# A change to a kernel

A Trainium2 kernel in raw Bass. Each change is traced through the code before it is run; then its result is given, and at the end why.

## The inputs

From the reference program:

~~~python
kernel_name = 'mk_lm_tower_d1_tok_ids512_r4_a945ba'
~~~

The reference program's inputs, by name, type and shape:

~~~text
x: int32 [16, 128]
mask_BS_f1_0: float32 [16, 128]
fside_BS_emb: float32 [16, 128]
L0_tok_pos: float32 [128, 128]
L0_tok_g1: float32 [128]
L0_tok_b1: float32 [128]
L0_tok_conv_w: float32 [3, 128, 256]
L0_tok_conv_b: float32 [256]
L0_tok_g2: float32 [128]
L0_tok_b2: float32 [128]
L0_attn_Wq: float32 [128, 128]
L0_attn_Wk: float32 [128, 128]
L0_attn_Wv: float32 [128, 128]
L0_ffn_Wr: float32 [128, 16]
L0_ffn_br: float32 [16]
L0_ffn_W1: float32 [16, 128, 256]
L0_ffn_b1: float32 [16, 256]
L0_ffn_W2: float32 [16, 256, 128]
L0_ffn_b2: float32 [16, 128]
~~~

## The kernel

This version passes the check below. Parts that the changes do not touch are left out, as marked.

~~~python
from contextlib import ExitStack
import concourse.bass as bass
from concourse import mybir
F32 = mybir.dt.float32
BF16 = mybir.dt.bfloat16
I32 = mybir.dt.int32
U32 = mybir.dt.uint32
ALU = mybir.AluOpType
ACT = mybir.ActivationFunctionType
AX_X = mybir.AxisListType.X
P = 128
LN_EPS = 1e-5
Q_THRESH = K_THRESH = 0.25
V_THRESH = 0.3
MASK_THRESH = 0.1
TOPK_FLOOR = 1e-9
TOPK = 2
RSQRT_SEED = float(0x5F3759DF)
ROW = 136
ROW_PLACE, ROW_FIRST = 128, 129
def tower_kernel(nc, x, emb, pos, g1, b1, conv_w, conv_b, g2, b2, Wq, Wk, Wv, Wr, br, W1, fb1, W2, fb2, out):
    SEQS, L = x.shape
    ROWS_EMB, D = emb.shape
    TAPS = conv_w.shape[0]
    EXPERTS, _, HID = W1.shape
    assert L == P and D == P and HID == 2 * P
    T = SEQS * L
    GS = 4
    GROUPS = SEQS // GS
    N = GS * L
    PAD = TAPS - 1
    REGION = T + P
    DUMMY = EXPERTS * REGION
    SLOTS = DUMMY + P
    FULL = TOPK * T // P
    TILES = FULL + EXPERTS
    U = 8
    assert FULL % U == 0 and TILES % U == 0
    NOWHERE = float(1 << 20)
    slots = nc.dram_tensor("slots", [SLOTS, ROW], F32).ap()
    parts = nc.dram_tensor("parts", [TOPK * T, D], F32).ap()
    with ExitStack() as ctx:
        def sb(name, shape, dt=F32):
            return ctx.enter_context(nc.sbuf_tensor(name, shape, dt))
        def sem(name):
            return ctx.enter_context(nc.semaphore(name))
        bank = [ctx.enter_context(nc.psum_tensor(f"bank{i}", [P, 512], F32)) for i in range(8)]
# ... lines 48 to 74 left out
        zero_rows = sb("zero_rows", [P, ROW])
        onehot = sb("onehot", [ROWS_EMB, GROUPS, N])
        work_a = sb("work_a", [P, GROUPS, N])
# ... lines 78 to 80 left out
        x1T = sb("x1T", [P, GROUPS, GS, PAD + L])
        h0 = sb("h0", [P, GROUPS, N])
        h1 = sb("h1", [P, GROUPS, N])
        spike_q = sb("spike_q", [P, GROUPS, N], BF16)
        spike_k = sb("spike_k", [P, GROUPS, N], BF16)
        spike_v = sb("spike_v", [P, GROUPS, N], BF16)
        routed = sb("routed", [P, GROUPS, N], BF16)
        stage = sb("stage", [P, GROUPS, GS, ROW])
        LNS = 4
        stats = sb("stats", [P, LNS, GROUPS, GS, 6])
        mean_var = sb("mean_var", [P, LNS, GROUPS, GS, 2])
        rs_work = sb("rs_work", [P, LNS, GROUPS, 10, GS])
        probs = sb("probs", [P, GROUPS, 4, GS * EXPERTS])
        row_stat = sb("row_stat", [P, GROUPS, 4, GS])
        top8 = sb("top8", [P, GROUPS, GS, 8])
        top8_at = sb("top8_at", [P, GROUPS, GS, 8], U32)
        top_at = sb("top_at", [P, GROUPS, GS, TOPK])
        chosen = sb("chosen", [P, GROUPS, TOPK, GS * EXPERTS])
# ... lines 99 to 101 left out
        slot_of = sb("slot_of", [P, GROUPS, TOPK, GS], I32)
        slot_f = sb("slot_f", [P, GROUPS, TOPK * GS])
# ... lines 104 to 113 left out
        tile_expert = sb("tile_expert", [P, FULL])
        tile_w = sb("tile_w", [P, FULL], I32)
        tile_skip = sb("tile_skip", [P, FULL])
        tile_row_f = sb("tile_row_f", [P, FULL])
        tile_row = sb("tile_row", [P, FULL], I32)
        tail_row = sb("tail_row", [P, EXPERTS], I32)
        xt = sb("xt", [P, U, ROW])
        xtT = sb("xtT", [P, 2, P])
        hid = sb("hid", [P, 2, HID])
        act_h = sb("act_h", [P, 2, HID])
        act_hT = sb("act_hT", [P, 2, HID])
        other = sb("other", [P, U])
        place = sb("place", [P, U], I32)
        y_sb = sb("y_sb", [P, U, D])
        ids_in, emb_in, rows_in, conv_in, qkv_in = map(sem, ("ids_in", "emb_in", "rows_in", "conv_in", "qkv_in"))
        gb2_in, router_in, w1_in, w2_in, fb_in = map(sem, ("gb2_in", "router_in", "w1_in", "w2_in", "fb_in"))
        consts_ready = sem("consts_ready")
        pool_chain, dve_chain, dve_places = sem("pool_chain"), sem("dve_chain"), sem("dve_places")
        ids_ready, ids_spread, onehot_ready = map(sem, ("ids_ready", "ids_spread", "onehot_ready"))
        cols_psum, cols_ready, qkvT_psum, qkvT_ready = map(sem, ("cols_psum", "cols_ready", "qkvT_psum", "qkvT_ready"))
        x0_psum, x0_used = sem("x0_psum"), sem("x0_used")
        ln_ready = [sem(f"ln{i}_ready") for i in range(LNS)]
        normed = [sem(f"normed{i}") for i in range(LNS)]
        xhatT_psum, x1T_ready, convg_psum, conva_psum = map(sem, ("xhatT_psum", "x1T_ready", "convg_psum", "conva_psum"))
        tanh_ready, a_ready, glu_ready, zT_ready, z_psum = map(sem, ("tanh_ready", "a_ready", "glu_ready", "zT_ready", "z_psum"))
        scaled_ready, h0_ready = sem("scaled_ready"), sem("h0_ready")
        xaT_psum, xaT_ready, qkv_psum, spikes_ready = map(sem, ("xaT_psum", "xaT_ready", "qkv_psum", "spikes_ready"))
        score_psum, routed_ready, attn_psum, h1_ready = map(sem, ("score_psum", "routed_ready", "attn_psum", "h1_ready"))
        xfT_psum, xfT_ready, logits_psum = map(sem, ("xfT_psum", "xfT_ready", "logits_psum"))
        shifted_ready, exp_ready, chosen_ready, rank_psum, slots_ready = map(
            sem, ("shifted_ready", "exp_ready", "chosen_ready", "rank_psum", "slots_ready"))
        count_psum, count_ready, table_ready = map(sem, ("count_psum", "count_ready", "table_ready"))
        rows_out, zeros_out, dummy_out = map(sem, ("rows_out", "zeros_out", "dummy_out"))
        xt_in = [sem(f"xt_in{i}") for i in range(U)]
        placed = [sem(f"placed{i}") for i in range(U)]
        t_xT_psum, t_xT, t_h_psum, t_h, t_act, t_actT_psum, t_actT, t_y_psum, t_y, t_place = map(
            sem, ("t_xT_psum", "t_xT", "t_h_psum", "t_h", "t_act", "t_actT_psum", "t_actT", "t_y_psum", "t_y", "t_place"))
        parts_in = [sem(f"parts_in{g}") for g in range(GROUPS)]
        base_ready, y_out, stored = sem("base_ready"), sem("y_out"), sem("stored")
        def blocks(ap, s):
            return ap[:, s * P:(s + 1) * P]
        def by_seq(ap, n=P):
            return ap.rearrange("p (s n) -> p s n", n=n)
        STAGES = ["x0", "ln0", "xhatT", "conv", "glu", "z", "ln1", "scale", "ln2", "xaT", "qkv",
                  "score", "attn", "ln3", "xfT", "logits", "route", "rank"]
        BEHIND = 4
        def front(program):
            for step in range(len(STAGES) + BEHIND * (GROUPS - 1)):
                for g in range(GROUPS):
                    at = step - BEHIND * g
                    if 0 <= at < len(STAGES) and STAGES[at] in program:
                        program[STAGES[at]](g)
        TILE_STEPS = dict(load_expert=0, turn_x=0, evacuate_x=0, places=0, first=1, add_b1=1, gelu=2, turn_act=3,
                          evacuate_act=3, second=4, add_b2=4)
        def experts(**program):
            for step in range(TILES + max(TILE_STEPS.values())):
                for name, run in program.items():
                    if 0 <= step - TILE_STEPS[name] < TILES:
                        run(step - TILE_STEPS[name])
        def experts_of(eng):
            of = {}
            def load_expert(j):
                if j < FULL:
                    e = eng.value_load(tile_w[0:1, j:j + 1], min_val=0, max_val=EXPERTS - 1)
                    of[j] = bass.ds(e, 1)
                else:
                    of[j] = slice(j - FULL, j - FULL + 1)
            return load_expert, of.__getitem__
        def flat(ap):
            return ap.rearrange("p o n -> p (o n)")
        work = dict(x0=work_a, xhat=work_b, tanh=work_c, a=work_d, glu=work_a, zT=work_b,
                    zhat=work_c, scaled=work_d, xa=work_a, xaT=work_b, xfT=work_c)
        def zero_fill(eng, e):
            n = eng.value_load(count_i[0:1, e:e + 1], min_val=0, max_val=T)
            eng.dma_start(slots[bass.ds(n + e * REGION, P), :], zero_rows[:]).then_inc(zeros_out, 16)
        block = ctx.enter_context(nc.Block())
        @block.sync
        def _(sp):
# ... lines 192 to 209 left out
            sp.wait_ge(consts_ready, 1)
            sp.dma_start(slots[DUMMY:DUMMY + P, :], zero_rows[:]).then_inc(dummy_out, 16)
            sp.wait_ge(count_ready, 1)
            for e in range(EXPERTS // 2):
                zero_fill(sp, e)
            sp.wait_ge(table_ready, 1)
            sp.wait_ge(dummy_out, 16)
            sp.wait_ge(rows_out, 16 * TOPK * SEQS)
            for j in range(TILES):
                u = j % U
                if j < FULL:
                    row = sp.value_load(tile_row[0:1, j:j + 1], min_val=0, max_val=DUMMY)
                else:
                    row = sp.value_load(tail_row[0:1, j - FULL:j - FULL + 1], min_val=0, max_val=DUMMY - P)
                if j == FULL:
                    sp.wait_ge(zeros_out, 16 * EXPERTS)
                if j >= U:
                    sp.wait_ge(t_xT_psum, j - U + 1)
                    sp.wait_ge(t_place, j - U + 1)
                sp.dma_start(xt[:, u, :], slots[bass.ds(row, P), :]).then_inc(xt_in[u], 16)
            for u in range(U):
                sp.wait_ge(placed[u], 16 * (TILES // U))
            both = parts.rearrange("(k b p) d -> k p b d", k=TOPK, p=P)
            for g in range(GROUPS):
                for k, buf in enumerate((work_a, work_b)):
                    sp.dma_start(by_seq(buf[:, g, :]), both[k, :, g * GS:(g + 1) * GS, :]).then_inc(parts_in[g], 16)
            tokens = out.rearrange("b t d -> t b d")
            for g in range(GROUPS):
                sp.wait_ge(y_out, g + 1)
                sp.dma_start(tokens[:, g * GS:(g + 1) * GS, :], by_seq(work_c[:, g, :])).then_inc(stored, 16)
            sp.wait_ge(stored, 16 * GROUPS)
        @block.gpsimd
        def _(pool):
            done = [0]
            def link(ins):
                done[0] += 1
                ins.then_inc(pool_chain, 1)
                pool.wait_ge(pool_chain, done[0])
            pool.memset(ident[:], 0.0)
            pool.memset(ones_b[:], 1.0)
            pool.memset(zero_rows[:], 0.0)
            pool.memset(zeros_e[:], 0.0)
            pool.memset(causal[:], 1.0)
            pool.memset(stage[:], 0.0)
            pool.memset(chosen_sum[:, 0, :], 0.0)
            link(pool.memset(x1T[:], 0.0))
            link(pool.affine_select(out=ident[:], in_=ident[:], compare_op=ALU.not_equal, fill=1.0, base=0,
                                    pattern=[[-1, P]], channel_multiplier=1))
            pool.affine_select(out=causal[:], in_=causal[:], compare_op=ALU.is_ge, fill=0.0, base=0,
                               pattern=[[1, P]], channel_multiplier=-1)
            pool.affine_select(out=before_b[:], in_=ones_b[:], compare_op=ALU.is_gt, fill=0.0, base=0,
                               pattern=[[1, P]], channel_multiplier=-1)
            pool.iota(part_id[:], pattern=[[0, 1]], base=0, channel_multiplier=1, allow_small_or_imprecise_dtypes=True)
            pool.iota(expert_id[:], pattern=[[1, EXPERTS]], base=0, channel_multiplier=0,
                      allow_small_or_imprecise_dtypes=True)
            pool.iota(region_at[:], pattern=[[REGION, EXPERTS]], base=0, channel_multiplier=0,
                      allow_small_or_imprecise_dtypes=True)
            pool.iota(tile_id[:], pattern=[[1, FULL]], base=0, channel_multiplier=0,
                      allow_small_or_imprecise_dtypes=True)
            pool.iota(stage[:, :, :, ROW_PLACE:ROW_PLACE + 1], pattern=[[N, GROUPS], [P, GS], [0, 1]], base=T,
                      channel_multiplier=1, allow_small_or_imprecise_dtypes=True)
            pool.memset(zero_rows[:, ROW_PLACE:ROW_PLACE + 1], NOWHERE)
            pool.tensor_copy(ident_b[:], ident[:]).then_inc(consts_ready, 1)
            def add_x1(g):
                pool.wait_ge(glu_ready, g + 1)
                pool.tensor_tensor(by_seq(work["zT"][:, g, :]), by_seq(work["glu"][:, g, :]),
                                   x1T[:, g, :, PAD:], ALU.add).then_inc(zT_ready, 1)
            def scale_g2(g):
                if g == 0:
                    pool.wait_ge(gb2_in, 32)
                pool.wait_ge(normed[1], g + 1)
                pool.tensor_tensor(by_seq(work["scaled"][:, g, :]), by_seq(work["zhat"][:, g, :]),
                                   g2_bc[:].unsqueeze(1).broadcast_to([P, GS, D]), ALU.mult).then_inc(scaled_ready, 1)
            def scatter_rows(g):
                pool.wait_ge(slots_ready, g + 1)
                for s in range(GS):
                    for k in range(TOPK):
                        pool.indirect_dma_start(
                            out=slots, out_offset=bass.IndirectOffsetOnAxis(
                                ap=slot_of[:, g, k, s:s + 1].bitcast(U32), axis=0),
                            in_=stage[:, g, s, :], in_offset=None).then_inc(rows_out, 16)
            front(dict(glu=add_x1, scale=scale_g2, rank=scatter_rows))
            last_place = pool.to_reg(TOPK * T - 1)
            for j in range(TILES):
                u = j % U
                pool.wait_ge(t_y, j + 1)
                pool.wait_ge(t_place, j + 1)
                pool.indirect_dma_start(
                    out=parts, out_offset=bass.IndirectOffsetOnAxis(ap=place[:, u:u + 1].bitcast(U32), axis=0),
                    in_=y_sb[:, u, :], in_offset=None, bounds_check=last_place,
                    oob_is_err=False).then_inc(placed[u], 16)
        @block.scalar
        def _(act):
            act.wait_ge(cols_psum, 1)
            act.activation(cols4[:, 0:2], bank[7][:, 0:2], ACT.Copy)
            act.activation(cols4[:, 2:4], bank[7][:, 2:4], ACT.Copy, scale=0.5).then_inc(cols_ready, 1)
            act.wait_ge(qkvT_psum, 1)
            act.activation(wqkvT[:].rearrange("p w n -> p (w n)"), bank[6][:, 0:3 * D], ACT.Copy).then_inc(qkvT_ready, 1)
            act.wait_ge(cols_ready, 1)
            def normalise(g, which, src, dst):
                act.wait_ge(ln_ready[which], g + 1)
                for s in range(GS):
                    last = act.activation(dst[s], src[s], ACT.Identity, scale=rs_work[:, which, g, 8, s:s + 1],
                                          bias=rs_work[:, which, g, 9, s:s + 1])
                last.then_inc(normed[which], 1)
            def parts_of(buf, g):
                return [blocks(buf[:, g, :], s) for s in range(GS)]
            def norm_x0(g):
                normalise(g, 0, parts_of(work["x0"], g), parts_of(work["xhat"], g))
            def evacuate_x1T(g):
                act.wait_ge(xhatT_psum, g + 1)
                act.activation(x1T[:, g, :, PAD:], by_seq(bank[0][:]), ACT.Identity, scale=cols4[:, 0:1],
                               bias=cols4[:, 1:2]).then_inc(x1T_ready, 1)
            def gate(g):
                act.wait_ge(convg_psum, g + 1)
                act.activation(work["tanh"][:, g, :], bank[2][:], ACT.Tanh, scale=0.5,
                               bias=cols4[:, 3:4]).then_inc(tanh_ready, 1)
                act.wait_ge(conva_psum, g + 1)
                act.activation(work["a"][:, g, :], bank[3][:], ACT.Identity, scale=0.5,
                               bias=cols4[:, 2:3]).then_inc(a_ready, 1)
            def norm_z(g):
                normalise(g, 1, [blocks(bank[1], s) for s in range(GS)], parts_of(work["zhat"], g))
            def norm_h0(g):
                normalise(g, 2, parts_of(h0, g), parts_of(work["xa"], g))
            def evacuate_xaT(g):
                act.wait_ge(xaT_psum, g + 1)
                act.activation(work["xaT"][:, g, :], bank[1][:], ACT.Copy).then_inc(xaT_ready, 1)
            def norm_h1(g):
                normalise(g, 3, parts_of(h1, g), [stage[:, g, s, 0:D] for s in range(GS)])
            def evacuate_xfT(g):
                act.wait_ge(xfT_psum, g + 1)
                act.activation(work["xfT"][:, g, :], bank[6][:], ACT.Copy).then_inc(xfT_ready, 1)
            def exp_logits(g):
                act.wait_ge(shifted_ready, g + 1)
                act.activation(probs[:, g, 2, :], probs[:, g, 1, :], ACT.Exp).then_inc(exp_ready, 1)
            front(dict(ln0=norm_x0, xhatT=evacuate_x1T, conv=gate, ln1=norm_z, ln2=norm_h0, xaT=evacuate_xaT,
                       ln3=norm_h1, xfT=evacuate_xfT, route=exp_logits))
            act.wait_ge(count_ready, 1)
            for e in range(EXPERTS // 2, EXPERTS):
                zero_fill(act, e)
            def evacuate_x(j):
                b = j % 2
                act.wait_ge(t_xT_psum, j + 1)
                if j >= 2:
                    act.wait_ge(t_h_psum, j - 1)
                act.activation(xtT[:, b, :], bank[b][:, 0:P], ACT.Copy).then_inc(t_xT, 1)
            def gelu(j):
                b = j % 2
                act.wait_ge(t_h, j + 1)
                if j >= 2:
                    act.wait_ge(t_actT_psum, j - 1)
                act.activation(act_h[:, b, :], hid[:, b, :], ACT.Gelu).then_inc(t_act, 1)
            def evacuate_act(j):
                b = j % 2
                act.wait_ge(t_actT_psum, j + 1)
                if j >= 2:
                    act.wait_ge(t_y_psum, j - 1)
                act.activation(act_hT[:, b, :], bank[4 + b][:, 0:HID], ACT.Copy).then_inc(t_actT, 1)
            experts(evacuate_x=evacuate_x, evacuate_act=evacuate_act, gelu=gelu)
        @block.vector
        def _(dve):
            done = [0]
            def link(ins):
                done[0] += 1
                ins.then_inc(dve_chain, 1)
                dve.wait_ge(dve_chain, done[0])
            dve.wait_ge(ids_in, 16)
            link(dve.tensor_scalar(ids_f[:, 0, :], ids_i[:], 0.0, float(ROWS_EMB), ALU.is_lt, ALU.mult))
# ... lines 378 to 381 left out
            for g in range(GROUPS):
                dve.wait_ge(ids_spread, g + 1)
                dve.tensor_scalar(onehot[:, g, :], bank[2 + g][0:ROWS_EMB, :], part_id[0:ROWS_EMB, :], None,
                                  ALU.is_equal).then_inc(onehot_ready, 1)
            def rsqrt(g, which):
                w = [rs_work[:, which, g, i, :] for i in range(10)]
# ... lines 388 to 399 left out
                dve.scalar_tensor_tensor(out=w[9], in0=mean, scalar=-1.0, in1=w[8], op0=ALU.mult,
                                         op1=ALU.mult).then_inc(ln_ready[which], 1)
            def layer_stats(g, which, src):
                for s in range(GS):
                    last = dve.bn_stats(stats[:, which, g, s, :], blocks(src, s))
                link(last)
                for s in range(GS):
                    last = dve.bn_aggr(mean_var[:, which, g, s, :], stats[:, which, g, s, :])
                link(last)
                rsqrt(g, which)
            def add_pos(g):
                if g == 0:
                    dve.wait_ge(emb_in, 32)
                dve.wait_ge(x0_psum, g + 1)
                x0 = work["x0"][:, g, :]
                link(dve.tensor_tensor(by_seq(x0), by_seq(bank[0][:]), pos_sb[:].unsqueeze(1).broadcast_to([P, GS, D]),
                                       ALU.add))
                layer_stats(g, 0, x0)
            def glu(g):
                dve.wait_ge(tanh_ready, g + 1)
                dve.wait_ge(a_ready, g + 1)
                dve.scalar_tensor_tensor(out=work["glu"][:, g, :], in0=work["tanh"][:, g, :], scalar=1.0,
                                         in1=work["a"][:, g, :], op0=ALU.add, op1=ALU.mult).then_inc(glu_ready, 1)
            def stats_z(g):
                dve.wait_ge(z_psum, g + 1)
                layer_stats(g, 1, bank[1])
            def add_b2(g):
                dve.wait_ge(scaled_ready, g + 1)
                link(dve.tensor_tensor(by_seq(h0[:, g, :]), by_seq(work["scaled"][:, g, :]),
                                       b2_bc[:].unsqueeze(1).broadcast_to([P, GS, D]), ALU.add))
                layer_stats(g, 2, h0[:, g, :])
            def spikes(g):
                dve.wait_ge(qkv_psum, g + 1)
                dve.tensor_scalar(spike_q[:, g, :], bank[4][:], Q_THRESH, None, ALU.is_ge)
                dve.tensor_scalar(spike_k[:, g, :], bank[5][:], K_THRESH, None, ALU.is_ge)
                dve.tensor_scalar(spike_v[:, g, :], bank[6][:], V_THRESH, None, ALU.is_ge).then_inc(spikes_ready, 1)
            def route_mask(g):
                dve.wait_ge(score_psum, g + 1)
                dve.scalar_tensor_tensor(out=by_seq(routed[:, g, :]), in0=by_seq(bank[5][:]), scalar=MASK_THRESH,
                                         in1=causal[:].unsqueeze(1).broadcast_to([P, GS, P]), op0=ALU.is_gt,
                                         op1=ALU.mult).then_inc(routed_ready, 1)
            def add_attn(g):
                dve.wait_ge(attn_psum, g + 1)
                link(dve.tensor_tensor(h1[:, g, :], bank[4][:], h0[:, g, :], ALU.add))
                layer_stats(g, 3, h1[:, g, :])
            def by_expert(ap):
                return ap.rearrange("p (s e) -> p s e", e=EXPERTS)
            def over_experts(ap):
                return ap.unsqueeze(2).broadcast_to([P, GS, EXPERTS])
            def shift_logits(g):
                if g == 0:
                    dve.wait_ge(router_in, 32)
                dve.wait_ge(logits_psum, g + 1)
                logits, shifted = by_expert(probs[:, g, 0, :]), by_expert(probs[:, g, 1, :])
                link(dve.tensor_tensor(logits, by_expert(bank[7][:, 0:GS * EXPERTS]),
                                       br_bc[:].unsqueeze(1).broadcast_to([P, GS, EXPERTS]), ALU.add))
                link(dve.tensor_reduce(row_stat[:, g, 0, :], logits, AX_X, ALU.max))
                dve.tensor_tensor(shifted, logits, over_experts(row_stat[:, g, 0, :]),
                                  ALU.subtract).then_inc(shifted_ready, 1)
# ... lines 459 to 487 left out
            def slots_of(g):
                dve.wait_ge(rank_psum, g + 1)
                at = by_expert(rank_at[:, g, 0, :])
                link(dve.tensor_tensor(at, by_expert(bank[7][:, 64:64 + GS * EXPERTS]),
                                       region_at[:].unsqueeze(1).broadcast_to([P, GS, EXPERTS]), ALU.add))
                link(dve.tensor_tensor(rank_at[:, g, 1:3, :], chosen[:, g, :, :],
                                       rank_at[:, g, 0:1, :].broadcast_to([P, TOPK, GS * EXPERTS]), ALU.mult))
                link(dve.tensor_reduce(slot_f[:, g, :], rank_at[:, g, 1:3, :].rearrange("p k (s e) -> p (k s) e", e=EXPERTS),
                                       AX_X, ALU.add))
                dve.tensor_copy(slot_of[:, g, :, :].rearrange("p k s -> p (k s)"), slot_f[:, g, :])
                dve.wait_ge(normed[3], g + 1)
                dve.tensor_copy(stage[:, g, :, ROW_FIRST], top_at[:, g, :, 0]).then_inc(slots_ready, 1)
            front(dict(x0=add_pos, glu=glu, z=stats_z, scale=add_b2, qkv=spikes, score=route_mask, attn=add_attn,
                       logits=shift_logits, route=choose, rank=slots_of))
            dve.wait_ge(count_psum, 1)
            dve.tensor_copy(count_i[:], bank[7][:, 128:128 + EXPERTS]).then_inc(count_ready, 1)
            dve.wait_ge(count_ready, 1)
            link(dve.tensor_scalar(tiles_i[:], count_i[:], P.bit_length() - 1, None, ALU.logical_shift_right))
            link(dve.tensor_copy(tiles_f[:], tiles_i[:]))
            dve.tensor_scalar(skip_rows[:], tiles_f[:], -float(P), float(REGION), ALU.mult, ALU.add)
# ... lines 508 to 513 left out
            dve.tensor_tensor(skipped[:], done_before[:], skip_rows[:].unsqueeze(1).broadcast_to(every), ALU.mult)
            link(dve.tensor_reduce(tile_expert[:], done_before[:], AX_X, ALU.add))
            link(dve.tensor_reduce(tile_skip[:], skipped[:], AX_X, ALU.add))
            dve.tensor_scalar(tile_w[:], tile_expert[:], float(EXPERTS - 1), None, ALU.min)
            link(dve.scalar_tensor_tensor(out=tile_row_f[:], in0=tile_id[:], scalar=float(P), in1=tile_skip[:],
                                          op0=ALU.mult, op1=ALU.add))
            dve.tensor_scalar(tile_row[:], tile_row_f[:], float(DUMMY), None, ALU.min).then_inc(table_ready, 1)
            for g in range(GROUPS):
                last = dve.tensor_tensor(by_seq(h0[:, g, :]), by_seq(h1[:, g, :]), stage[:, g, :, 0:D], ALU.add)
            last.then_inc(base_ready, 1)
            dve.wait_ge(table_ready, 1)
            dve.wait_ge(fb_in, 32)
            load_expert, expert_of = experts_of(dve)
            def add_b1(j):
                b = j % 2
                dve.wait_ge(t_h_psum, j + 1)
                if j >= 2:
                    dve.wait_ge(t_act, j - 1)
                dve.tensor_tensor(hid[:, b, :], bank[2 + b][:, 0:HID], flat(fb1_bc[:, expert_of(j), :]),
                                  ALU.add).then_inc(t_h, 1)
            def places(j):
                u = j % U
                dve.wait_ge(xt_in[u], 16 * (j // U + 1))
                if j >= U:
                    dve.wait_ge(placed[u], 16 * (j // U))
                expert = tile_expert[:, j:j + 1] if j < FULL else float(j - FULL)
                dve.tensor_scalar(other[:, u:u + 1], xt[:, u, ROW_FIRST:ROW_FIRST + 1], expert, -float(T),
                                  ALU.is_equal, ALU.mult).then_inc(dve_places, 1)
                dve.wait_ge(dve_places, j + 1)
                dve.tensor_tensor(place[:, u:u + 1], other[:, u:u + 1], xt[:, u, ROW_PLACE:ROW_PLACE + 1],
                                  ALU.add).then_inc(t_place, 1)
            def add_b2(j):
                u, b = j % U, j % 2
                dve.wait_ge(t_y_psum, j + 1)
                if j >= U:
                    dve.wait_ge(placed[u], 16 * (j // U))
                dve.tensor_tensor(y_sb[:, u, :], bank[6 + b][:, 0:D], flat(fb2_bc[:, expert_of(j), :]),
                                  ALU.add).then_inc(t_y, 1)
            experts(load_expert=load_expert, add_b1=add_b1, places=places, add_b2=add_b2)
            for g in range(GROUPS):
                dve.wait_ge(parts_in[g], 32)
                for s in range(GS):
                    link_last = dve.scalar_tensor_tensor(
                        out=blocks(work_d[:, g, :], s), in0=blocks(work_a[:, g, :], s), scalar=w_top[:, g, 0, s:s + 1],
                        in1=blocks(h0[:, g, :], s), op0=ALU.mult, op1=ALU.add)
                link(link_last)
                for s in range(GS):
# ... lines 561 to 565 left out
        def _(pe):
# ... lines 567 to 581 left out
            last.then_inc(qkvT_psum, 1)
            def turn(dst, src):
                for s in range(GS):
                    last = pe.transpose(blocks(dst, s), src[s], ident[:])
                return last
            def parts_of(buf, g):
                return [blocks(buf[:, g, :], s) for s in range(GS)]
            def lookup(g):
                if g == 0:
                    pe.wait_ge(emb_in, 32)
                pe.wait_ge(onehot_ready, g + 1)
                if g >= 1:
                    pe.wait_ge(x1T_ready, g)
                for s in range(GS):
                    last = pe.matmul(blocks(bank[0], s), blocks(onehot[:, g, :], s), emb_sb[:], start=True, stop=True)
                last.then_inc(x0_psum, 1)
            def turn_xhat(g):
                pe.wait_ge(normed[0], g + 1)
                turn(bank[0], parts_of(work["xhat"], g)).then_inc(xhatT_psum, 1)
            def conv(g):
                if g == 0:
                    pe.wait_ge(conv_in, 16)
                pe.wait_ge(x1T_ready, g + 1)
                for half, acc, free, full in ((1, bank[2], tanh_ready, convg_psum), (0, bank[3], a_ready, conva_psum)):
                    if g >= 1:
                        pe.wait_ge(free, g)
                    for w in range(TAPS):
                        last = pe.matmul(by_seq(acc[:]), convw_sb[:, w, half * D:(half + 1) * D],
                                         x1T[:, g, :, w:w + L], start=(w == 0), stop=(w == TAPS - 1))
                    last.then_inc(full, 1)
            def turn_z(g):
                pe.wait_ge(zT_ready, g + 1)
                if g >= 1:
                    pe.wait_ge(xaT_ready, g)
                turn(bank[1], parts_of(work["zT"], g)).then_inc(z_psum, 1)
            def turn_xa(g):
                pe.wait_ge(normed[2], g + 1)
                turn(bank[1], parts_of(work["xa"], g)).then_inc(xaT_psum, 1)
            def project(g):
                if g == 0:
# ... lines 622 to 632 left out
            def score(g):
                pe.wait_ge(spikes_ready, g + 1)
                for s in range(GS):
                    last = pe.matmul(blocks(bank[5], s), blocks(spike_k[:, g, :], s), blocks(spike_q[:, g, :], s),
                                     start=True, stop=True)
                last.then_inc(score_psum, 1)
            def attend(g):
                pe.wait_ge(routed_ready, g + 1)
                for s in range(GS):
                    last = pe.matmul(blocks(bank[4], s), blocks(routed[:, g, :], s), blocks(spike_v[:, g, :], s),
                                     start=True, stop=True)
                last.then_inc(attn_psum, 1)
            def turn_xf(g):
                pe.wait_ge(normed[3], g + 1)
                turn(bank[6], [stage[:, g, s, 0:D] for s in range(GS)]).then_inc(xfT_psum, 1)
            def router(g):
                if g == 0:
                    pe.wait_ge(router_in, 32)
                pe.wait_ge(xfT_ready, g + 1)
                if g >= 1:
                    pe.wait_ge(slots_ready, g)
                for s in range(GS):
                    last = pe.matmul(bank[7][:, s * EXPERTS:(s + 1) * EXPERTS], blocks(work["xfT"][:, g, :], s),
                                     wr_sb[:], start=True, stop=True)
                last.then_inc(logits_psum, 1)
            def rank(g):
                pe.wait_ge(chosen_ready, 2 * g + 2)
                ranks = bank[7][:, 64:64 + GS * EXPERTS]
# ... lines 661 to 666 left out
                pe.matmul(ranks.rearrange("p (s e) -> p s e", e=EXPERTS), ones_b[:],
                          chosen_sum[:, g, :].unsqueeze(1).broadcast_to([P, GS, EXPERTS]),
                          start=False, stop=True).then_inc(rank_psum, 1)
                if g == GROUPS - 1:
                    pe.wait_ge(slots_ready, GROUPS)
                    pe.matmul(bank[7][:, 128:128 + EXPERTS], ones_b[:], chosen_sum[:, GROUPS, :],
                              start=True, stop=True).then_inc(count_psum, 1)
            front(dict(x0=lookup, xhatT=turn_xhat, conv=conv, z=turn_z, xaT=turn_xa, qkv=project, score=score,
                       attn=attend, xfT=turn_xf, logits=router, rank=rank))
            pe.wait_ge(table_ready, 1)
            pe.wait_ge(w1_in, 16)
            pe.wait_ge(w2_in, 16)
            load_expert, expert_of = experts_of(pe)
            def turn_x(j):
                u, b = j % U, j % 2
                pe.wait_ge(xt_in[u], 16 * (j // U + 1))
                if j >= 2:
                    pe.wait_ge(t_xT, j - 1)
                pe.transpose(bank[b][:, 0:P], xt[:, u, 0:D], ident[:]).then_inc(t_xT_psum, 1)
            def first(j):
                b = j % 2
                pe.wait_ge(t_xT, j + 1)
                if j >= 2:
                    pe.wait_ge(t_h, j - 1)
                pe.matmul(bank[2 + b][:, 0:HID], xtT[:, b, :], flat(w1_sb[:, expert_of(j), :]),
                          start=True, stop=True).then_inc(t_h_psum, 1)
            def turn_act(j):
                b = j % 2
                pe.wait_ge(t_act, j + 1)
                if j >= 2:
                    pe.wait_ge(t_actT, j - 1)
                for c in range(2):
                    last = pe.transpose(bank[4 + b][:, c * P:(c + 1) * P], act_h[:, b, c * P:(c + 1) * P], ident[:])
                last.then_inc(t_actT_psum, 1)
            def second(j):
                b = j % 2
                pe.wait_ge(t_actT, j + 1)
                if j >= 2:
                    pe.wait_ge(t_y, j - 1)
                for c in range(2):
                    last = pe.matmul(bank[6 + b][:, 0:D], act_hT[:, b, c * P:(c + 1) * P],
                                     flat(w2_sb[:, expert_of(j), c, :]), start=(c == 0), stop=(c == 1))
                last.then_inc(t_y_psum, 1)
            experts(load_expert=load_expert, turn_x=turn_x, turn_act=turn_act, second=second, first=first)
_INS = ["x", "fside_BS_emb", "L0_tok_pos", "L0_tok_g1", "L0_tok_b1", "L0_tok_conv_w", "L0_tok_conv_b", "L0_tok_g2",
        "L0_tok_b2", "L0_attn_Wq", "L0_attn_Wk", "L0_attn_Wv", "L0_ffn_Wr", "L0_ffn_br", "L0_ffn_W1", "L0_ffn_b1",
        "L0_ffn_W2", "L0_ffn_b2"]
def kernel(**inputs):
# ... lines 715 to 720 left out
    for name in _INS:
        a = _np.ascontiguousarray(inputs[name])
        arrays[f"in_{name}_dram"] = a
        args.append(nc.dram_tensor(f"in_{name}_dram", a.shape, _mybir.dt.from_np(a.dtype), kind="ExternalInput").ap())
    args.append(nc.dram_tensor("out_0_dram", (16, 128, 128), _mybir.dt.float32, kind="ExternalOutput").ap())
# ... lines 726 to 729 left out
~~~

## The check

Each version is built for the chip and then run in the instruction-level simulator with its race detector on. The run must end, and the outputs must be finite and agree with the reference within bounds. A version can fail by a data race, a semaphore race, a deadlock, NaN or inf, wrong values, a read of memory that it has not written, or a refusal by the build. The simulator fills memory that was never written with NaN and refuses most reads of bytes that still belong to an earlier tile.

## Change 1, to the kernel above

~~~diff
--- before.py
+++ after.py
@@ -16,8 +16,8 @@
 TOPK_FLOOR = 1e-9
 TOPK = 2
 RSQRT_SEED = float(0x5F3759DF)
-ROW = 136
-ROW_PLACE, ROW_FIRST = 128, 129
+ROW = 132
+ROW_PLACE = 128
 def tower_kernel(nc, x, emb, pos, g1, b1, conv_w, conv_b, g2, b2, Wq, Wk, Wv, Wr, br, W1, fb1, W2, fb2, out):
     SEQS, L = x.shape
     ROWS_EMB, D = emb.shape
@@ -34,9 +34,9 @@
     SLOTS = DUMMY + P
     FULL = TOPK * T // P
     TILES = FULL + EXPERTS
-    U = 8
-    assert FULL % U == 0 and TILES % U == 0
-    NOWHERE = float(1 << 20)
+    U = 16
+    assert TILES % U == 0
+    NOWHERE = 1 << 20
     slots = nc.dram_tensor("slots", [SLOTS, ROW], F32).ap()
     parts = nc.dram_tensor("parts", [TOPK * T, D], F32).ap()
     with ExitStack() as ctx:
@@ -85,7 +85,7 @@
         spike_k = sb("spike_k", [P, GROUPS, N], BF16)
         spike_v = sb("spike_v", [P, GROUPS, N], BF16)
         routed = sb("routed", [P, GROUPS, N], BF16)
-        stage = sb("stage", [P, GROUPS, GS, ROW])
+        stage = sb("stage", [P, TOPK, GROUPS, GS, ROW])
         LNS = 4
         stats = sb("stats", [P, LNS, GROUPS, GS, 6])
         mean_var = sb("mean_var", [P, LNS, GROUPS, GS, 2])
@@ -122,13 +122,11 @@
         hid = sb("hid", [P, 2, HID])
         act_h = sb("act_h", [P, 2, HID])
         act_hT = sb("act_hT", [P, 2, HID])
-        other = sb("other", [P, U])
-        place = sb("place", [P, U], I32)
-        y_sb = sb("y_sb", [P, U, D])
+        y_sb = work_a[:].rearrange("p g (s d) -> p (g s) d", d=D)
         ids_in, emb_in, rows_in, conv_in, qkv_in = map(sem, ("ids_in", "emb_in", "rows_in", "conv_in", "qkv_in"))
         gb2_in, router_in, w1_in, w2_in, fb_in = map(sem, ("gb2_in", "router_in", "w1_in", "w2_in", "fb_in"))
         consts_ready = sem("consts_ready")
-        pool_chain, dve_chain, dve_places = sem("pool_chain"), sem("dve_chain"), sem("dve_places")
+        pool_chain, dve_chain = sem("pool_chain"), sem("dve_chain")
         ids_ready, ids_spread, onehot_ready = map(sem, ("ids_ready", "ids_spread", "onehot_ready"))
         cols_psum, cols_ready, qkvT_psum, qkvT_ready = map(sem, ("cols_psum", "cols_ready", "qkvT_psum", "qkvT_ready"))
         x0_psum, x0_used = sem("x0_psum"), sem("x0_used")
@@ -143,11 +141,12 @@
         shifted_ready, exp_ready, chosen_ready, rank_psum, slots_ready = map(
             sem, ("shifted_ready", "exp_ready", "chosen_ready", "rank_psum", "slots_ready"))
         count_psum, count_ready, table_ready = map(sem, ("count_psum", "count_ready", "table_ready"))
+        staged = sem("staged")
         rows_out, zeros_out, dummy_out = map(sem, ("rows_out", "zeros_out", "dummy_out"))
         xt_in = [sem(f"xt_in{i}") for i in range(U)]
         placed = [sem(f"placed{i}") for i in range(U)]
-        t_xT_psum, t_xT, t_h_psum, t_h, t_act, t_actT_psum, t_actT, t_y_psum, t_y, t_place = map(
-            sem, ("t_xT_psum", "t_xT", "t_h_psum", "t_h", "t_act", "t_actT_psum", "t_actT", "t_y_psum", "t_y", "t_place"))
+        t_xT_psum, t_xT, t_h_psum, t_h, t_act, t_actT_psum, t_actT, t_y_psum, t_y = map(
+            sem, ("t_xT_psum", "t_xT", "t_h_psum", "t_h", "t_act", "t_actT_psum", "t_actT", "t_y_psum", "t_y"))
         parts_in = [sem(f"parts_in{g}") for g in range(GROUPS)]
         base_ready, y_out, stored = sem("base_ready"), sem("y_out"), sem("stored")
         def blocks(ap, s):
@@ -163,7 +162,7 @@
                     at = step - BEHIND * g
                     if 0 <= at < len(STAGES) and STAGES[at] in program:
                         program[STAGES[at]](g)
-        TILE_STEPS = dict(load_expert=0, turn_x=0, evacuate_x=0, places=0, first=1, add_b1=1, gelu=2, turn_act=3,
+        TILE_STEPS = dict(load_expert=0, turn_x=0, evacuate_x=0, first=1, add_b1=1, gelu=2, turn_act=3,
                           evacuate_act=3, second=4, add_b2=4)
         def experts(**program):
             for step in range(TILES + max(TILE_STEPS.values())):
@@ -224,8 +223,7 @@
                 if j == FULL:
                     sp.wait_ge(zeros_out, 16 * EXPERTS)
                 if j >= U:
-                    sp.wait_ge(t_xT_psum, j - U + 1)
-                    sp.wait_ge(t_place, j - U + 1)
+                    sp.wait_ge(placed[u], 16 * (j // U))
                 sp.dma_start(xt[:, u, :], slots[bass.ds(row, P), :]).then_inc(xt_in[u], 16)
             for u in range(U):
                 sp.wait_ge(placed[u], 16 * (TILES // U))
@@ -250,7 +248,7 @@
             pool.memset(zero_rows[:], 0.0)
             pool.memset(zeros_e[:], 0.0)
             pool.memset(causal[:], 1.0)
-            pool.memset(stage[:], 0.0)
+            pool.memset(stage[:, :, :, :, D:], 0.0)
             pool.memset(chosen_sum[:, 0, :], 0.0)
             link(pool.memset(x1T[:], 0.0))
             link(pool.affine_select(out=ident[:], in_=ident[:], compare_op=ALU.not_equal, fill=1.0, base=0,
@@ -266,9 +264,10 @@
                       allow_small_or_imprecise_dtypes=True)
             pool.iota(tile_id[:], pattern=[[1, FULL]], base=0, channel_multiplier=0,
                       allow_small_or_imprecise_dtypes=True)
-            pool.iota(stage[:, :, :, ROW_PLACE:ROW_PLACE + 1], pattern=[[N, GROUPS], [P, GS], [0, 1]], base=T,
-                      channel_multiplier=1, allow_small_or_imprecise_dtypes=True)
-            pool.memset(zero_rows[:, ROW_PLACE:ROW_PLACE + 1], NOWHERE)
+            for k in range(TOPK):
+                pool.iota(stage[:, k, :, :, ROW_PLACE:ROW_PLACE + 1].bitcast(I32), pattern=[[N, GROUPS], [P, GS], [0, 1]],
+                          base=k * T, channel_multiplier=1)
+            pool.memset(zero_rows[:, ROW_PLACE:ROW_PLACE + 1].bitcast(I32), NOWHERE)
             pool.tensor_copy(ident_b[:], ident[:]).then_inc(consts_ready, 1)
             def add_x1(g):
                 pool.wait_ge(glu_ready, g + 1)
@@ -280,22 +279,25 @@
                 pool.wait_ge(normed[1], g + 1)
                 pool.tensor_tensor(by_seq(work["scaled"][:, g, :]), by_seq(work["zhat"][:, g, :]),
                                    g2_bc[:].unsqueeze(1).broadcast_to([P, GS, D]), ALU.mult).then_inc(scaled_ready, 1)
+            def copy_rows(g):
+                pool.wait_ge(normed[3], g + 1)
+                pool.tensor_copy(stage[:, 1, g, :, 0:D], stage[:, 0, g, :, 0:D]).then_inc(staged, 1)
             def scatter_rows(g):
+                pool.wait_ge(staged, g + 1)
                 pool.wait_ge(slots_ready, g + 1)
                 for s in range(GS):
                     for k in range(TOPK):
                         pool.indirect_dma_start(
                             out=slots, out_offset=bass.IndirectOffsetOnAxis(
                                 ap=slot_of[:, g, k, s:s + 1].bitcast(U32), axis=0),
-                            in_=stage[:, g, s, :], in_offset=None).then_inc(rows_out, 16)
-            front(dict(glu=add_x1, scale=scale_g2, rank=scatter_rows))
+                            in_=stage[:, k, g, s, :], in_offset=None).then_inc(rows_out, 16)
+            front(dict(glu=add_x1, scale=scale_g2, ln3=copy_rows, rank=scatter_rows))
             last_place = pool.to_reg(TOPK * T - 1)
             for j in range(TILES):
                 u = j % U
                 pool.wait_ge(t_y, j + 1)
-                pool.wait_ge(t_place, j + 1)
                 pool.indirect_dma_start(
-                    out=parts, out_offset=bass.IndirectOffsetOnAxis(ap=place[:, u:u + 1].bitcast(U32), axis=0),
+                    out=parts, out_offset=bass.IndirectOffsetOnAxis(ap=xt[:, u, ROW_PLACE:ROW_PLACE + 1].bitcast(U32), axis=0),
                     in_=y_sb[:, u, :], in_offset=None, bounds_check=last_place,
                     oob_is_err=False).then_inc(placed[u], 16)
         @block.scalar
@@ -335,7 +337,7 @@
                 act.wait_ge(xaT_psum, g + 1)
                 act.activation(work["xaT"][:, g, :], bank[1][:], ACT.Copy).then_inc(xaT_ready, 1)
             def norm_h1(g):
-                normalise(g, 3, parts_of(h1, g), [stage[:, g, s, 0:D] for s in range(GS)])
+                normalise(g, 3, parts_of(h1, g), [stage[:, 0, g, s, 0:D] for s in range(GS)])
             def evacuate_xfT(g):
                 act.wait_ge(xfT_psum, g + 1)
                 act.activation(work["xfT"][:, g, :], bank[6][:], ACT.Copy).then_inc(xfT_ready, 1)
@@ -350,20 +352,14 @@
             def evacuate_x(j):
                 b = j % 2
                 act.wait_ge(t_xT_psum, j + 1)
-                if j >= 2:
-                    act.wait_ge(t_h_psum, j - 1)
                 act.activation(xtT[:, b, :], bank[b][:, 0:P], ACT.Copy).then_inc(t_xT, 1)
             def gelu(j):
                 b = j % 2
                 act.wait_ge(t_h, j + 1)
-                if j >= 2:
-                    act.wait_ge(t_actT_psum, j - 1)
                 act.activation(act_h[:, b, :], hid[:, b, :], ACT.Gelu).then_inc(t_act, 1)
             def evacuate_act(j):
                 b = j % 2
                 act.wait_ge(t_actT_psum, j + 1)
-                if j >= 2:
-                    act.wait_ge(t_y_psum, j - 1)
                 act.activation(act_hT[:, b, :], bank[4 + b][:, 0:HID], ACT.Copy).then_inc(t_actT, 1)
             experts(evacuate_x=evacuate_x, evacuate_act=evacuate_act, gelu=gelu)
         @block.vector
@@ -494,9 +490,8 @@
                                        rank_at[:, g, 0:1, :].broadcast_to([P, TOPK, GS * EXPERTS]), ALU.mult))
                 link(dve.tensor_reduce(slot_f[:, g, :], rank_at[:, g, 1:3, :].rearrange("p k (s e) -> p (k s) e", e=EXPERTS),
                                        AX_X, ALU.add))
-                dve.tensor_copy(slot_of[:, g, :, :].rearrange("p k s -> p (k s)"), slot_f[:, g, :])
-                dve.wait_ge(normed[3], g + 1)
-                dve.tensor_copy(stage[:, g, :, ROW_FIRST], top_at[:, g, :, 0]).then_inc(slots_ready, 1)
+                dve.tensor_copy(slot_of[:, g, :, :].rearrange("p k s -> p (k s)"),
+                                slot_f[:, g, :]).then_inc(slots_ready, 1)
             front(dict(x0=add_pos, glu=glu, z=stats_z, scale=add_b2, qkv=spikes, score=route_mask, attn=add_attn,
                        logits=shift_logits, route=choose, rank=slots_of))
             dve.wait_ge(count_psum, 1)
@@ -519,7 +514,7 @@
                                           op0=ALU.mult, op1=ALU.add))
             dve.tensor_scalar(tile_row[:], tile_row_f[:], float(DUMMY), None, ALU.min).then_inc(table_ready, 1)
             for g in range(GROUPS):
-                last = dve.tensor_tensor(by_seq(h0[:, g, :]), by_seq(h1[:, g, :]), stage[:, g, :, 0:D], ALU.add)
+                last = dve.tensor_tensor(by_seq(h0[:, g, :]), by_seq(h1[:, g, :]), stage[:, 0, g, :, 0:D], ALU.add)
             last.then_inc(base_ready, 1)
             dve.wait_ge(table_ready, 1)
             dve.wait_ge(fb_in, 32)
@@ -527,29 +522,14 @@
             def add_b1(j):
                 b = j % 2
                 dve.wait_ge(t_h_psum, j + 1)
-                if j >= 2:
-                    dve.wait_ge(t_act, j - 1)
                 dve.tensor_tensor(hid[:, b, :], bank[2 + b][:, 0:HID], flat(fb1_bc[:, expert_of(j), :]),
                                   ALU.add).then_inc(t_h, 1)
-            def places(j):
-                u = j % U
-                dve.wait_ge(xt_in[u], 16 * (j // U + 1))
-                if j >= U:
-                    dve.wait_ge(placed[u], 16 * (j // U))
-                expert = tile_expert[:, j:j + 1] if j < FULL else float(j - FULL)
-                dve.tensor_scalar(other[:, u:u + 1], xt[:, u, ROW_FIRST:ROW_FIRST + 1], expert, -float(T),
-                                  ALU.is_equal, ALU.mult).then_inc(dve_places, 1)
-                dve.wait_ge(dve_places, j + 1)
-                dve.tensor_tensor(place[:, u:u + 1], other[:, u:u + 1], xt[:, u, ROW_PLACE:ROW_PLACE + 1],
-                                  ALU.add).then_inc(t_place, 1)
             def add_b2(j):
                 u, b = j % U, j % 2
                 dve.wait_ge(t_y_psum, j + 1)
-                if j >= U:
-                    dve.wait_ge(placed[u], 16 * (j // U))
                 dve.tensor_tensor(y_sb[:, u, :], bank[6 + b][:, 0:D], flat(fb2_bc[:, expert_of(j), :]),
                                   ALU.add).then_inc(t_y, 1)
-            experts(load_expert=load_expert, add_b1=add_b1, places=places, add_b2=add_b2)
+            experts(load_expert=load_expert, add_b2=add_b2, add_b1=add_b1)
             for g in range(GROUPS):
                 dve.wait_ge(parts_in[g], 32)
                 for s in range(GS):
@@ -644,7 +624,7 @@
                 last.then_inc(attn_psum, 1)
             def turn_xf(g):
                 pe.wait_ge(normed[3], g + 1)
-                turn(bank[6], [stage[:, g, s, 0:D] for s in range(GS)]).then_inc(xfT_psum, 1)
+                turn(bank[6], [stage[:, 0, g, s, 0:D] for s in range(GS)]).then_inc(xfT_psum, 1)
             def router(g):
                 if g == 0:
                     pe.wait_ge(router_in, 32)
@@ -680,29 +660,21 @@
             def turn_x(j):
                 u, b = j % U, j % 2
                 pe.wait_ge(xt_in[u], 16 * (j // U + 1))
-                if j >= 2:
-                    pe.wait_ge(t_xT, j - 1)
                 pe.transpose(bank[b][:, 0:P], xt[:, u, 0:D], ident[:]).then_inc(t_xT_psum, 1)
             def first(j):
                 b = j % 2
                 pe.wait_ge(t_xT, j + 1)
-                if j >= 2:
-                    pe.wait_ge(t_h, j - 1)
                 pe.matmul(bank[2 + b][:, 0:HID], xtT[:, b, :], flat(w1_sb[:, expert_of(j), :]),
                           start=True, stop=True).then_inc(t_h_psum, 1)
             def turn_act(j):
                 b = j % 2
                 pe.wait_ge(t_act, j + 1)
-                if j >= 2:
-                    pe.wait_ge(t_actT, j - 1)
                 for c in range(2):
                     last = pe.transpose(bank[4 + b][:, c * P:(c + 1) * P], act_h[:, b, c * P:(c + 1) * P], ident[:])
                 last.then_inc(t_actT_psum, 1)
             def second(j):
                 b = j % 2
                 pe.wait_ge(t_actT, j + 1)
-                if j >= 2:
-                    pe.wait_ge(t_y, j - 1)
                 for c in range(2):
                     last = pe.matmul(bank[6 + b][:, 0:D], act_hT[:, b, c * P:(c + 1) * P],
                                      flat(w2_sb[:, expert_of(j), c, :]), start=(c == 0), stop=(c == 1))
~~~

### Trace

**Step 1. The diff in order.**
- Constants: `ROW` 136→132, `ROW_FIRST` dropped, `U` 8→16, the `FULL % U` assert dropped, `NOWHERE` an integer.
- `stage` gains a `TOPK` dimension; `other` and `place` go; `y_sb` becomes a view of `work_a`.
- Semaphores: `dve_places` and `t_place` go, `staged` arrives, `xt_in` and `placed` become 16 each.
- `places` leaves `TILE_STEPS` and the DVE program.
- SP: the refill of `xt` waits on `placed[u]` alone.
- Pool: `stage` memset limited to `D:`, integer iotas and memset through `bitcast(I32)`, new `copy_rows`, a scatter per `k`, final scatter indexed from `xt`.
- ACT: three `j >= 2` waits removed; `stage[:, 0, ...]` in `norm_h1`.
- DVE: the `normed[3]` wait removed, `add_b1` and `add_b2` waits removed, order now `load_expert, add_b2, add_b1`.
- PE: four `j >= 2` waits removed; `stage[:, 0, ...]` in `turn_xf`.

**Step 2. Sizes and the assert.** The output shape gives SEQS = 16, T = 2048, GROUPS = 4, N = 512, FULL = 32. Does `TILES % U == 0` hold? The old assert makes EXPERTS a multiple of 8. Bank 7 puts ranks at 64 and counts at 128, each after `GS * EXPERTS` columns, which fits EXPERTS = 16 exactly. Then TILES = 48 and 48 % 16 = 0. EXPERTS = 8 would trip the assert (40 % 16 = 8); the column layout speaks for 16. Semaphores come to about 112, and the Trainium skill's overview gives 256 per core. `stage` and `xt` grow by about 12 KiB and `y_sb` returns 4 KiB. The SBUF total needs declarations left out, so it is not formed.

**Step 3. Place numbers.** The old value was T + token, less T for the first expert. The new iota writes `base=k * T`, so 0 + token and 2048 + token. The output `[P, 4, 4, 1]` matches its pattern. `bitcast(I32)` keeps 4-byte elements. Padding rows hold 1<<20, above `last_place` = 4095, so they are dropped. The base memset of columns `D:` precedes the iotas, with `link` waits between. Columns 0:D come from ACT for k = 0 and from `copy_rows` for k = 1, so all 132 columns are written before the scatter.

**Step 4. `copy_rows` and the dropped DVE wait.** Is the k = 0 scatter ordered after ACT's write? Pool waits `normed[3]` in `copy_rows(g)`, then `staged` and `slots_ready` before the DMA. The later DVE read of `stage[:, 0, ...]` into `h0` follows `logits_psum`, which PE reaches only after `turn_xf` waited on `normed[3]`. Pool at step 13 + 4g waits on ACT at that step, and ACT needs only earlier Pool work for it, so no cycle appears.

**Step 5. `xt` and `y_sb` reuse.** Take j = 16, u = 0. SP waits `placed[0]` ≥ 16, given by scatter 0 when complete. That scatter waited `t_y` ≥ 1, which follows `second(0)` and `turn_x(0)`, so the transpose, the index column and `y_sb[0]` are all free. `add_b2(16)` has no own `placed` wait, but its `t_y_psum` descends from `xt_in[0]` ≥ 32, which descends from `placed[0]`. j = 47 uses u = 15 and waits `placed[15]` ≥ 32. SP refills `work_a` with `parts` only after every `placed` reaches 48. The old readers of `work_a` (x0, glu, xa) end in the front chain before any `t_y_psum`.

**Step 6. Expert pipeline, banks 0 to 5.** In step s, PE issues `turn_x(s)`, `turn_act(s-3)`, `second(s-4)`, `first(s-1)`.
- `turn_x(j)` over bank `b` needs `t_xT` ≥ j-1: `first(j-2)` in step j-1 waits exactly that.
- `first(j)` over bank `2+b` needs `add_b1(j-2)`: `turn_act(j-2)`, earlier in step j+1, waits `t_act` ≥ j-1, and that gelu waited `t_h` ≥ j-1. For j = 47 the index is 45, which exists.
- `turn_act(j)` over bank `4+b` needs `t_actT` ≥ j-1: `second(j-2)` in step j+2 waits it.

**Step 7. SBUF double buffers.**
- `xtT`: `evacuate_x(j)` waits `turn_x(j)`, behind `first(j-2)` on PE; the Trainium skill's TensorE page says matmuls start and complete in program order.
- `hid`: `add_b1(j)` waits `first(j)`, behind `turn_act(j-2)`, which waited `t_act` ≥ j-1.
- `act_h`: ACT runs `evacuate_act(j-2)`, waiting `t_actT_psum` ≥ j-1, a step before `gelu(j)`.
- `act_hT`: `evacuate_act(j)` waits `turn_act(j)` in PE step j+3, behind `second(j-2)` in step j+2.

**Step 8. Banks 6 and 7.** `second(j)` overwrites the bank that `add_b2(j-2)` reads, and `pe.wait_ge(t_y, j - 1)` is gone. What replaces it? In PE step j+4, `turn_act(j+1)` comes first and waits `t_act` ≥ j+2. `gelu(j+1)` waited `t_h` ≥ j+2, raised by `add_b1(j+1)` in DVE step j+2. There the new order puts `add_b2(j-2)` just before it, and the VectorE queue is strict FIFO with a drain between operations. First trip j = 2: `turn_act(3)` covers `add_b2(0)`. Middle j = 20: `turn_act(21)` covers `add_b2(18)`. So the reordering was made to carry this edge.

**Step 9. The last trip.** For j = 47 the step is 51, and `turn_act(48)` fails the test `0 <= step - TILE_STEPS[name] < TILES`, so it is not issued. What else does PE wait on before `second(47)`?
- `t_actT` ≥ 48, from `evacuate_act(47)`, which waits `t_actT_psum` ≥ 48 from `turn_act(47)`.
- `turn_act(47)` in step 50 waited `t_act` ≥ 48, hence `t_h` ≥ 48, hence `add_b1(47)` in DVE step 48. Before that stands `add_b2(44)`.
- `add_b2(45)` is in DVE step 49, after `add_b1(47)`, and no PE or ACT wait sees it. ACT waits on nothing from DVE after `gelu(47)`, and `expert_of` for j ≥ 32 is a plain slice.

Thus `second(47)` writes `bank[7][:, 0:D]` while `add_b2(45)` may still be reading `bank[7][:, 0:D]`, with no edge between them. The preceding `second(46)` is safe, since `turn_act(47)` covers `add_b2(44)`. The Trainium skill's PSUM page calls a TensorE write beside a VectorE read of one bank and quadrant a collision that hardware does not arbitrate.

**Step 10. Deadlock with the new DVE order.** Does `add_b2(s-4)` before `add_b1(s-1)` block? `second(s-4)` needs `turn_act(s-3)` ahead of it, which goes back to `add_b1(s-3)` in DVE step s-2. The chain goes backwards only.

**Step 11. Weighing.** The refill of `xt` and the alias of `y_sb` are ordered, and the place numbers hold. The one open edge is the pipeline's tail: the substitute for the removed `t_y` wait needs a following tile, and tile 47 has none. Values could come out right by timing, but the lack of order exists on every schedule and the race detector should report it on bank 7. A build refusal over unseen space is the lesser risk. The forecast is a data race.

Verdict before the run: it fails with a data race (chance of passing: 10 in 100).

### Result

The version failed with a data race.

~~~text
PsumBankConflict: PSUM bank conflict (core 0): PE WRITE(bank7) and the earlier DVE READ(bank7) both use PSUM bank 7, partitions 0-31, and nothing orders them: the earlier instruction is DVE instruction #570 and engine PE is only synchronized with DVE instructions through #569.
Prior Instruction I-3416 : DVE TensorTensor wait:S[t_y_psum]>=46 out=[dt.float32@work_a_set+1664:[[2048, 128], [1, 128]]] in=[dt.float32@bank7_set:[[512, 128], [1, 128]], dt.float32@fb2_bc_set+1664:[[2048, 128], [1, 128]]] op=AluOpType.add  update:S[t_y]++1
Current Instruction I-4972 :  PE Matmult wait:S[t_actT]>=48 out=[dt.float32@bank7_set:[[512, 128], [1, 128]]] in=[dt.float32@w2_sb_set+3840:[[4096, 128], [1, 128]], dt.float32@act_hT_set+256:[[512, 128], [1, 128]]] start_tensor_calc=True stop_tensor_calc=False tile_size=(128, 128) tile_position=(0, 0) 
~~~

## Trying a fix

Step 9 of the trace found this fault. The read `wait:S[t_y_psum]>=46` is `add_b2(45)`, DVE #570. The write `wait:S[t_actT]>=48` is the first matmul of `second(47)`. PE is ordered only through #569, so it needs `t_y` at 46.

~~~diff
--- before.py
+++ after.py
@@ -676,4 +676,6 @@
                 b = j % 2
                 pe.wait_ge(t_actT, j + 1)
+                if j == TILES - 1:
+                    pe.wait_ge(t_y, j - 1)
                 for c in range(2):
                     last = pe.matmul(bank[6 + b][:, 0:D], act_hT[:, b, c * P:(c + 1) * P],
~~~

For j = 47 the wait asks `t_y` ≥ 46, raised by `add_b2(45)`, the last reader of bank 7. That add needs only `second(45)` and earlier DVE work, so no cycle forms. Tiles up to 46 keep the cover of `turn_act(j + 1)`. The later `t_y` increments follow the counted ones on DVE. The other banks and buffers have their cover at the tail too. What remains is a hidden fault in left-out lines or in values. Chance of passing: 90 in 100.

The patched version passed the check.

The pass confirms that `t_y` at 46 orders `second(47)` after `add_b2(45)`; the patched version was not run on a chip. The patch cures the fault: it adds only the missing edge and gives up only the chance for `second(47)` to overlap that add. No further place to mend shows. The forecast's "the last reader of bank 7" is false: `add_b2(47)` reads it later, after `second(47)`.

## Why change 1 failed

A wait on another engine covers only the instructions up to the one whose increment it counts, and what stands behind that one on its queue is not ordered by that wait; this follows from the queue order and the semaphore counts in the code. Before the change, `pe.wait_ge(t_y, j - 1)` in `second` protected the bank for j from 2 up.

A chip is exposed too: the Trainium skill's PSUM page says such a collision is not arbitrated. Whether DVE would ever be late enough was not run.

The trace in hindsight. The forecast before the run of change 1 was right. Step 9 decided it, and Step 8 placed the covered tiles correctly. Step 2 inferred EXPERTS = 16 from the column layout without the printed shape. The message bears it out: `fb2_bc_set` has a row of 2048 = 16 × 128, and its offset 1664 = 13 × 128 is expert 45 − 32. The SBUF total left open in Step 2 is settled, since the build produced a program. The patched version, which adds only the one wait, settles in the simulator the reuse of `xt` and `work_a`, the integer places and the other removed waits.

To carry over. When waits of a software pipeline are dropped because a later tile's instruction carries the order, run the last tiles by hand: where that later instruction is not issued, the dropped wait must stay unless another edge gives the same order.
